# A change to a kernel

A Trainium2 kernel in raw Bass. Each change is traced through the code before it is run; then its result is given, and at the end why.

## The inputs

From the reference program:

~~~python
kernel_name = 'mk_audio_tower_d2_tok_audfeat2048_r4_93aef8'
~~~

The reference program's inputs, by name, type and shape:

~~~text
x: float32 [16, 750, 512]
L0_attn_W_dt_in: float32 [64, 512]
L0_attn_W_dt_out: float32 [512, 64]
L0_attn_b_dt_out: float32 [512]
L0_attn_W_B: float32 [16, 512]
L0_attn_W_C: float32 [16, 512]
L0_attn_D: float32 [512]
L0_attn_A_log: float32 [512, 16]
L0_ffn_w_gate: float32 [2048, 512]
L0_ffn_w_up: float32 [2048, 512]
L0_ffn_w_down: float32 [512, 2048]
L1_attn_W_in: float32 [512, 1536]
L1_attn_b_in: float32 [1536]
L1_attn_W_out: float32 [512, 512]
L1_attn_b_out: float32 [512]
L1_attn_gamma: float32 [512]
L1_attn_beta: float32 [512]
L1_ffn_W1: float32 [2048, 512]
L1_ffn_W2: float32 [512, 2048]
~~~

## The kernel

This version passes the check below. Parts that the changes do not touch are left out, as marked.

~~~python
import math
import numpy as np
import concourse.bass as bass
from concourse import mybir
from contextlib import ExitStack
# ... lines 6 to 12 stand in the diff
    AX = mybir.AxisListType.X
    BATCH, C3, D = x.shape
    SEQ = C3 // 3
    PAIRS = BATCH // 2
    TK = SEQ // 2
    NT = 4
    TOK = NT * TK
    P = 128
    KC = D // P
# ... lines 22 to 24 left out
    FF = w_gate.shape[0]
    FC = FF // P
# ... lines 27 to 32 left out
    SOFT_SCALE = 1.0 / math.sqrt(SEQ)
    RSQRT_SEED = 1597463007.0
# ... lines 35 to 40 stand in the diff
        def sb(name, shape, dt=fp32):
            return ctx.enter_context(nc.sbuf_tensor(name, shape, dt))
        def sem(name):
            return ctx.enter_context(nc.semaphore(name))
        gate8 = sb("gate8", [P, KC, FF], fp8)
        up8 = sb("up8", [P, KC, FF], fp8)
        down8 = sb("down8", [P, FC, D], fp8)
        win = sb("win", [P, KC, 3 * D])
        wout = sb("wout", [P, KC, D])
        wproj = sb("wproj", [P, KC, PJ])
        wdt = sb("wdt", [RANK, D])
        ident = sb("ident", [P, P])
        identb = sb("identb", [P, P], bf16)
        ones = sb("ones", [P, P])
        cosb = sb("cosb", [TK, 2, P])
        sinb = sb("sinb", [TK, 2, P])
        bkv = sb("bkv", [TK, 2 * D])
        bout = sb("bout", [TK, D])
# ... lines 59 to 76 left out
        rsum = sb("rsum", [P, KC])
        rinv = sb("rinv", [P, KC])
        u = sb("u", [P, KC, TOK])
        dt = sb("dt", [P, KC, TOK])
        yacc = sb("yacc", [P, KC, TOK])
        decay = sb("decay", [P, NA, GN, TOK])
        sx = sb("sx", [P, NBUF, GN, TOK])
        lg = sx[:, :, :, :].rearrange("p a b n -> p (a b) n")
        bb = sb("bb", [P, 2, GN, TOK])
        cb = sb("cb", [P, 2, GN, TOK])
        hB = sb("hB", [TK, NT, D])
        Z = sb("Z", [P, 4, D])
        X = sb("X", [P, 4, D])
        M = sb("M", [P, 2048])
        N = sb("N", [P, 2048])
        zB = Z[0:TK]
        pbuf = [Z[0:TK].rearrange("p a b -> p (a b)"), N[0:TK, :]]
        xq = X[:, 0:2, :].rearrange("p a b -> p (a b)").bitcast(bf16).rearrange("p (k t) -> p k t", k=KC)
        xT = X[:, :, 0:TOK]
        pq = M[0:TK, 0:1024].bitcast(bf16)
        zq = pq.rearrange("p (a b) -> p a b", a=NT)
        pT = M[:, 1024:2048].bitcast(bf16).rearrange("p (f t) -> p f t", f=FC)
        kv = [N[0:TK, n * 1024:(n + 1) * 1024].rearrange("p (a b) -> p a b", a=2) for n in range(2)]
        rot = [M[0:TK, n * 512:(n + 1) * 512].rearrange("p (a b) -> p a b", a=2) for n in range(2)]
        rt1 = M[0:TK, 1536:1792].rearrange("p (a b) -> p a b", a=2)
# ... lines 102 to 107 stand in the diff
        ob = X[0:TK]
        stT = sb("stT", [TK, 2, 6]); mvT = sb("mvT", [TK, 2, 2]); rT = sb("rT", [TK, 4, 2])
        stB = sb("stB", [TK, NT, 6]); mvB = sb("mvB", [TK, NT, 2]); rB = sb("rB", [TK, 4, 8])
        cB = sb("cB", [TK, 8, NT])
# ... lines 112 to 117 stand in the diff
        small_in = sem("small_in")
        wload = [sem(f"wload{n}") for n in range(2)]
        wfree = [sem(f"wfree{n}") for n in range(2)]
        wsum_pe, wmean_ps = sem("wsum_pe"), sem("wmean_ps")
# ... lines 122 to 127 stand in the diff
        et_ps, h_ps = sem("et_ps"), sem("h_ps")
        qkv_free = sem("qkv_free")
# ... lines 130 to 149 left out
        n_free = sem("n_free")
        m_free = sem("m_free")
        w1_in = [sem(f"w1_in{n}") for n in range(2)]
# ... lines 153 to 164 stand in the diff
                res.append(step)
                for n, stream in enumerate(streams):
# ... lines 167 to 173 left out
            for n, stream in enumerate(streams):
                res += [step for step, _ in stream[at_[n]:]]
# ... lines 176 to 184 left out
        def steps_b(t):
            out_ = []
            def b_(share, *steps):
                for step in steps:
                    out_.append((step, share))
# ... lines 190 to 193 left out
            for j in range(NT + 2):
# ... lines 195 to 202 left out
                if j < NT:
                    b_(AT_G, ("G", j, 2), ("G", j, 3), ("Gl", j))
                if 0 < j <= NT:
                    b_(AT_G, ("Qp", j - 1), ("Qc", j - 1))
# ... lines 207 to 213 left out
            b_(AT_X1, ("X1",))
            t_(("T_in", 1))
            b_(0, *[("X_t", c, 1) for c in range(KC)])
            for j in range(NT + 1):
                if j < NT:
                    b_(AT_KV, ("KV", j))
                if j > 0:
                    b_(0, ("KP", j - 1))
                if j == 1:
                    t_(("T_ln", 0), ("T_st", 0), ("T_c", 0))
            b_(AT_Q, ("Qt", 0))
            t_(("T_v", 1))
            b_(AT_Q, ("Qt", 1))
            t_(("T_s", 1, 0))
            b_(AT_Q, ("Qt", 2))
# ... lines 229 to 235 stand in the diff
            t_(("T_s", 1, 2), ("T_s", 1, 3))
            b_(AT_O, ("O", 1), ("O", 2))
# ... lines 238 to 243 stand in the diff
                f = g - AHEAD
                if g < FC:
                    b_(AT_H, ("H", g))
# ... lines 247 to 259 stand in the diff
            for n in range(STEPS):
                if n % KC == 0 and n // KC + 1 < GROUPS:
# ... lines 262 to 264 left out
                out_ += [(("SC", n), 1)]
            return out_
# ... lines 267 to 273 stand in the diff
            if t and b:
                head += [("T_in", 0), ("T_v", 0)]
            head += [("A_t", j) for j in range(NT)] + [("F_f",)]
            if t and b:
                head += [("T_s", 0, 0), ("T_s", 0, 1)]
            head = [step for step in head if (s if step[0][0] == "F" else b)]
            body = merge(steps_b(t), steps_s() if s else []) if b else \
                merge(steps_w(w), steps_s() if s else [], steps_t() if t else [])
            if not s:
                body = [step for step in body if step[0] != "HB"]
            tail = [] if b or not s else [("HB",)]
            for j in range(NT):
# ... lines 286 to 296 stand in the diff
                rnd(i + 2, i + 1, i)
            rnd(None, PAIRS - 1, PAIRS - 2)
            rnd(None, None, PAIRS - 1)
# ... lines 300 to 302 left out
        def _(sp):
            at = {}
# ... lines 305 to 309 left out
            for n in range(2):
                sp.sem_inc(w1_free[n], 1)
                sp.sem_inc(w2_free[n], 1)
            sp.sem_inc(out_st, 64)
            col = lambda v: v.rearrange("(c p) -> p c", p=P)
            loads = [(win[:, :, :], w_in.rearrange("(c p) n -> p c n", p=P)),
# ... lines 316 to 318 left out
                     (bkv[:, :], b_in[D:3 * D].partition_broadcast(TK)),
                     (bout[:, :], b_out.partition_broadcast(TK)),
                     (acoef[:, :, :], a_log.rearrange("(c p) n -> p c n", p=P)),
                     (dcol[:, :], col(d_skip)), (bdt[:, :], col(b_dt_out)), (bq[:, :], col(b_in[0:D])),
# ... lines 323 to 329 left out
            stage = [Z, X]
# ... lines 331 to 333 left out
            w2v = w2.rearrange("(c p) (f n) -> f p c n", p=P, f=FC)
# ... lines 335 to 339 left out
                sp.dma_start(stage[n % 2][:, :, :], views[n // 4][n % 4]).then_inc(wload[n % 2], 16)
# ... lines 341 to 350 stand in the diff
                sp.dma_start(stage[f % 2][:, 0, :], w1v[f]).then_inc(wt_in[f % 2], 16)
                sp.dma_start(stage[f % 2][:, 1, :].rearrange("p (c n) -> p c n", c=KC), w2v[f]).then_inc(wt_in[f % 2], 16)
                if f >= 1:
                    w_store(f - 1)
                if f == FC - 1:
                    w_store(f)
            def t_in(n):
                sp.wait_ge(qkv_free, 1)
                sp.sem_inc(qkv_free, -1)
                src = one(x.rearrange("(i b) (g p) n -> i b p g n", b=2, p=TK), at["t"])[:, n]
                sp.dma_start(qkv[0:TK, :, :], src.rearrange("a p g n -> (a p) g n")).then_inc(x_in, 16)
            def t_st(n):
                sp.wait_ge(h_sp, 1)
                sp.sem_inc(h_sp, -1)
                dst = one(h_dram, at["t"])[:, 2 * n:2 * n + 2].rearrange("a t p n -> p (a t) n")
# ... lines 366 to 369 left out
            def f_bc():
                sp.wait_ge(bc_sp, 1)
                sp.sem_inc(bc_sp, -1)
                sp.dma_start(one(bc_dram, at["s"]).rearrange("a r n -> (a r) n"), proj[RANK:PJ, :]).then_inc(bc_st, 16)
                sp.wait_ge(bc_st, 16)
                sp.sem_inc(bc_st, -16)
            def s_bc(g):
                sp.wait_ge(bc_free[g % 2], 1)
                sp.sem_inc(bc_free[g % 2], -1)
                for dst, r0 in ((bb, GN * g), (cb, NS + GN * g)):
                    src = one(bc_dram, at["s"])[:, r0:r0 + GN].rearrange("a r n -> (a r n)")
                    sp.dma_start(dst[:, g % 2].rearrange("p a n -> p (a n)"), src.partition_broadcast(P))\
                        .then_inc(bc_in[g % 2], 16)
            def load_hb():
                sp.wait_ge(n_free, 1)
                sp.sem_inc(n_free, -1)
                sp.dma_start(N[0:TK, :].rearrange("p (a b) -> p a b", a=NT), one(h_dram, at["s"]).rearrange("a t p n -> p (a t) n")).then_inc(hb_in, 16)
            def stream_w1(f):
                sp.wait_ge(w1_free[f % 2], 1)
                sp.sem_inc(w1_free[f % 2], -1)
# ... lines 390 to 403 stand in the diff
                dst = one(out.rearrange("(i b) (t p) n -> i (b t) p n", b=2, p=TK), at["b"])[:, j]
                sp.dma_start(dst.rearrange("a p n -> (a p) n"), ob[:, j, :]).then_inc(out_st, 16)
            walk(sp, {"T_in": t_in, "T_st": t_st, "F_bc": f_bc, "BC": s_bc, "HB": load_hb, "W1": stream_w1,
                      "W2": stream_w2, "OUT": store_out, "WM": w_piece, "WT": w_piece, "WL": w_lookup}, at)
            sp.wait_ge(out_st, 64)
        @block.tensor
        def _(pe):
            at = {}
            mm = nc.tensor.matmul
# ... lines 413 to 426 left out
            def w_sums():
# ... lines 428 to 431 left out
                mm(bank[2][:, 0:12], ones[:, :], wsum[:, :], start=True, stop=True).then_inc(wmean_ps, 1)
            def w_ternary(n):
                pe.wait_ge(tern_pe, 1)
                pe.sem_inc(tern_pe, -1)
                tern = M[:, 1024 * (n % 2):1024 * (n % 2) + 1024].bitcast(bf16)
# ... lines 437 to 443 left out
            def w_lookup(f):
                pe.wait_ge(wt_in[f % 2], 32)
                pe.sem_inc(wt_in[f % 2], -32)
                for half in range(2):
                    b = 2 + 2 * (f % 2) + half
                    pe.wait_ge(bank_free[b], 1)
                    pe.sem_inc(bank_free[b], -1)
# ... lines 451 to 456 stand in the diff
                for half in range(2):
                    pe.wait_ge(bank_free[half], 1)
                    pe.sem_inc(bank_free[half], -1)
                    for c in range(2):
                        for k in range(2):
                            sc = 2 * half + c
                            last = tr(bank[half][:, c * SEQ + k * TK:c * SEQ + (k + 1) * TK],
                                      qkv[0:TK, 4 + k, sc * P:(sc + 1) * P], ident[0:TK, 0:TK])
                    last.then_inc(vt_ps, 1)
            def t_s(n, c):
                pe.wait_ge(bank_free[c % 2], 1)
                pe.sem_inc(bank_free[c % 2], -1)
                for k in range(2):
                    last = mm(bank[c % 2][:, :], qkv[0:TK, k, c * P:(c + 1) * P], qkv[0:TK, 2 + k, :], start=k == 0, stop=k == 1)
                last.then_inc(sc_ps, 1)
            def t_e(n, c):
# ... lines 473 to 477 left out
                elif c > 1:
# ... lines 479 to 544 left out
            def quant_t(j):
                for half in range(2):
                    pe.wait_ge(pq_pe, 1)
                    pe.sem_inc(pq_pe, -1)
                    pe.wait_ge(bank_free[6 + half], 1)
                    pe.sem_inc(bank_free[6 + half], -1)
# ... lines 551 to 561 left out
            def x_t(c, which):
                if c == 0:
                    pe.wait_ge(z1_pe, 1)
                    pe.sem_inc(z1_pe, -1)
                pe.wait_ge(bank_free[6 + c % 2], 1)
                pe.sem_inc(bank_free[6 + c % 2], -1)
                for j in range(NT):
                    last = tr(bank[6 + c % 2][:, j * TK:(j + 1) * TK], zB[:, j, c * P:(c + 1) * P], ident[0:TK, 0:TK])
                last.then_inc(xt_ps, 1)
# ... lines 571 to 582 left out
            def col_sums():
# ... lines 584 to 587 left out
                for j in range(NT):
                    for k in range(KC):
                        o = (j // 2) * 2 * KC + k * 2 + j % 2
                        last = mm(bank[6][:, o:o + 1], prod[:, j, k * P:(k + 1) * P], n2[:, 0, j:j + 1], start=True, stop=True)
                last.then_inc(a_ps, 1)
            def q_t(c):
# ... lines 594 to 596 left out
                for k in range(KC):
                    last = mm(bank[b][:, 0:TOK], win[:, k, c * P:(c + 1) * P], xT[:, k, :], start=k == 0, stop=k == KC - 1)
                last.then_inc(q_ps, 1)
            def attn_out(j):
# ... lines 601 to 606 left out
                for k in range(KC):
                    last = mm(bank[b][0:TK, :], yT[:, k, j * TK:(j + 1) * TK], wout[:, k, :], start=k == 0, stop=k == KC - 1)
                last.then_inc(o_ps, 1)
            def ff_up(f):
# ... lines 611 to 613 left out
                pe.wait_ge(w1_in[f % 2], 16)
                pe.sem_inc(w1_in[f % 2], -16)
# ... lines 616 to 623 stand in the diff
                pe.sem_inc(w2_in[f % 2], -16)
                pe.wait_ge(af_pe, 1)
                pe.sem_inc(af_pe, -1)
                for j in range(NT):
# ... lines 628 to 639 stand in the diff
            A = nc.scalar.activation
            def self_done(n=1):
# ... lines 642 to 647 left out
            A(acoef[:, :, :], acoef[:, :, :], ACT.Exp).then_inc(act_link, 1)
# ... lines 649 to 652 left out
            A(wproj[:, :, :], bank[0][:, :].rearrange("p (c n) -> p c n", c=KC)[:, :, 0:PJ], ACT.Copy).then_inc(bank_free[0], 1)
            A(wdt[:, :], bank[1][0:RANK, :], ACT.Copy).then_inc(bank_free[1], 1)
            A(acoef[:, :, :], acoef[:, :, :], ACT.Copy, scale=-1.0).then_inc(act_link, 1)
            self_done()
            act.sem_inc(setup_sp, 1)
            def w_ternary(n):
                m, q = n // 4, n % 4
                for g in range(4):
# ... lines 661 to 666 left out
                    A(dst, src, ACT.Copy, saturate=False).then_inc(bank_free[2 + g], 1)
                act.sem_inc(tern_free, 1)
            def w_lookup(f):
                if f >= 2:
                    act.wait_ge(wt_evac, 1)
                    act.sem_inc(wt_evac, -1)
                for half in range(2):
                    act.wait_ge(wt_ps, 1)
                    act.sem_inc(wt_ps, -1)
                    A(M[:, 1024 * (f % 2) + half * D:1024 * (f % 2) + (half + 1) * D], bank[2 + 2 * (f % 2) + half][:, :], ACT.Copy)\
                        .then_inc(act_link, 1)
                act.wait_ge(act_link, 2)
                act.sem_inc(act_link, -2)
                act.sem_inc(bank_free[2 + 2 * (f % 2)], 1)
# ... lines 681 to 686 stand in the diff
            def t_v(n):
                for half in range(2):
                    act.wait_ge(vt_ps, 1)
                    act.sem_inc(vt_ps, -1)
                    A(vT[:, 2 * half:2 * half + 2, :].rearrange("p a n -> p (a n)"), bank[half][:, 0:TOK], ACT.Copy)\
                        .then_inc(bank_free[half], 1)
            def t_s(n, c):
                act.wait_ge(mx_act, 1)
                act.sem_inc(mx_act, -1)
                A(e[:, c, :], bank[c % 2][:, :], ACT.Exp, bias=nms[:, c:c + 1], scale=SOFT_SCALE,
                  accum_out=rsum[:, c:c + 1]).then_inc(e_exp, 1)
            def t_e(n, c):
                act.wait_ge(et_ps, 1)
                act.sem_inc(et_ps, -1)
                A(eT[:, c, :], bank[c % 2][:, :], ACT.Copy).then_inc(bank_free[c % 2], 1)
            def t_h(n, c):
# ... lines 703 to 706 left out
                A(z[:, 2 * n + c, :], bank[c][0:TK, :], ACT.Copy).then_inc(h_dve, 1)
            def f_z(c):
                act.wait_ge(zt_ps, 1)
                act.sem_inc(zt_ps, -1)
                A(u[:, c, :], bank[c % 2][:, 0:TOK], ACT.Copy).then_inc(bank_free[c % 2], 1)
            def f_p():
# ... lines 713 to 715 left out
                A(proj, bank[0][0:PJ, 0:TOK], ACT.Copy).then_inc(bank_free[0], 1)
            def f_d(c):
# ... lines 718 to 722 left out
                A(lg[:, c, :], bank[b][:, 0:TOK], ACT.Abs, bias=bdt[:, c:c + 1]).then_inc(act_side, 1)
                act.wait_ge(act_side, c + 1)
                act.sem_inc(bank_free[b], 1)
            def f_e():
                act.sem_inc(act_side, -KC)
                A(lg, lg, ACT.Exp, scale=-1.0).then_inc(act_link, 1)
                self_done()
                A(lg, lg, ACT.Ln, bias=1.0).then_inc(lg_dve, 1)
# ... lines 731 to 742 left out
            def a_t(j):
# ... lines 744 to 749 left out
                A(xq[:, :, j * TK:(j + 1) * TK], src, ACT.Copy).then_inc(bank_free[6 + j % 2], 1)
# ... lines 751 to 760 left out
            def gate_up(j, c):
                act.wait_ge(g_ps, 1)
                act.sem_inc(g_ps, -1)
                A(pbuf[j % 2][:, c * D:(c + 1) * D], bank[2 + 2 * (c % 2)][0:TK, :], ACT.Silu, scale=cB[:, 2, j:j + 1])\
# ... lines 765 to 772 left out
            def quant(j):
                act.wait_ge(k_act, 1)
                act.sem_inc(k_act, -1)
                for half in range(2):
                    v = pbuf[j % 2][:, half * 1024:(half + 1) * 1024]
                    A(v, v, ACT.Identity, scale=pc[:, 5, j:j + 1], bias=magic[0:TK, :]).then_inc(q_dve, 1)
            def quant_out(j):
                for half in range(2):
                    act.wait_ge(pt_ps, 1)
                    act.sem_inc(pt_ps, -1)
                    src = bankb[6 + half].rearrange("p (k n) -> p k n", n=P)[:, :, 0:TK]
                    A(pT[:, 8 * half:8 * half + 8, 0:TK], src, ACT.Copy).then_inc(bank_free[6 + half], 1)
            def x_t(c, which):
                act.wait_ge(xt_ps, 1)
                act.sem_inc(xt_ps, -1)
# ... lines 788 to 793 stand in the diff
                act.wait_ge(kv_act, 1)
                act.sem_inc(kv_act, -1)
                for o in range(2):
                    A(junk[:, :], kv[j % 2][:, o, :], ACT.Square, accum_out=n2[:, o, j:j + 1]).then_inc(act_link, 1)
                    self_done()
                act.sem_inc(nn_dve, 1)
            def ff_up(f):
                act.wait_ge(hf_ps, 1)
                act.sem_inc(hf_ps, -1)
                act.sem_inc(w1_free[f % 2], 1)
                A(hq[f % 4], bank[6 + f % 2][:, 0:TOK], ACT.Identity, scale=10.0, bias=magic[:, :]).then_inc(hq_dve, 1)
# ... lines 805 to 811 stand in the diff
                       "WL": w_lookup}, at)
        @block.vector
        def _(dve):
            at = {}
            V = nc.vector
            def link(ins):
                ins.then_inc(dve_link, 1)
                dve.wait_ge(dve_link, 1)
                dve.sem_inc(dve_link, -1)
            def rsqrt(w, y, t, between=()):
                between = list(between)
                def step(ins):
# ... lines 824 to 828 left out
                step(V.tensor_scalar(y.bitcast(i32), w.bitcast(i32), -0.5, RSQRT_SEED, ALU.mult, ALU.add))
                for _ in range(3):
                    step(V.scalar_tensor_tensor(t, y, -0.5, y, ALU.mult, ALU.mult))
                    step(V.tensor_tensor(t, t, w, ALU.mult))
                    step(V.scalar_tensor_tensor(y, t, 1.5, y, ALU.add, ALU.mult))
                assert not between
            def w_abs(n):
                dve.wait_ge(wload[n % 2], 16)
                dve.sem_inc(wload[n % 2], -16)
                link(V.tensor_reduce(wsum[:, n:n + 1], (Z, X)[n % 2][:, :, :].rearrange("p a b -> p (a b)"), AX, ALU.add,
                                     apply_absolute_value=True))
                dve.sem_inc(wfree[n % 2], 1)
            def w_means():
# ... lines 842 to 844 left out
                link(V.tensor_reduce(wmean[:, :], bank[2][:, 0:12].rearrange("p (a b) -> p a b", b=4), AX, ALU.add))
                dve.sem_inc(bank_free[2], 1)
                link(V.tensor_scalar(wmean[:, :], wmean[:, :], 1.0 / (FF * D), 1e-5, ALU.mult, ALU.max))
                link(V.reciprocal(wscale[:, :], wmean[:, :]))
            def w_ternary(n):
# ... lines 850 to 855 left out
                src = (Z, X)[n % 2][:, :, :].rearrange("p a b -> p (a b)")
                tern = M[:, 1024 * (n % 2):1024 * (n % 2) + 1024].bitcast(bf16)
                neg = N[:, 0:1024].bitcast(bf16)
                V.tensor_scalar(tern, src, wscale[:, m:m + 1], 0.5, ALU.mult, ALU.is_gt).then_inc(dve_link, 1)
                V.tensor_scalar(neg, src, wscale[:, m:m + 1], -0.5, ALU.mult, ALU.is_lt).then_inc(dve_link, 1)
# ... lines 861 to 863 left out
                link(V.tensor_tensor(tern, tern, neg, ALU.subtract))
                dve.sem_inc(tern_pe, 1)
# ... lines 866 to 872 stand in the diff
                link(V.tensor_reduce(nmx[:, c:c + 1], bank[c % 2][:, :], AX, ALU.max))
                V.tensor_scalar(nms[:, c:c + 1], nmx[:, c:c + 1], -SOFT_SCALE, None, ALU.mult).then_inc(mx_act, 1)
            def t_n(n, c):
                dve.wait_ge(e_exp, 1)
                dve.sem_inc(e_exp, -1)
                link(V.reciprocal(rinv[:, c:c + 1], rsum[:, c:c + 1]))
# ... lines 879 to 895 left out
            def t_c(n):
                dve.wait_ge(h_free, 1)
                dve.sem_inc(h_free, -1)
                for j in range(2):
                    V.tensor_scalar(z[:, 2 * n + j, :], z[:, 2 * n + j, :], mvT[:, j, 0:1], rT[:, 1, j:j + 1],
                                    ALU.subtract, ALU.mult).then_inc(dve_link, 1)
# ... lines 902 to 962 left out
            def centre(rcol):
                for j in range(NT):
                    V.tensor_scalar(zB[:, j, :], hB[:, j, :], mvB[:, j, 0:1], rB[:, 1, rcol + j:rcol + j + 1],
                                    ALU.subtract, ALU.mult).then_inc(dve_link, 1)
                dve.wait_ge(dve_link, NT)
                dve.sem_inc(dve_link, -NT)
            def ln_1():
                stats()
                link(V.tensor_scalar(rB[:, 0, 0:NT], mvB[:, :, 1], 1.0 + 1e-6, 1e-11, ALU.mult, ALU.add))
                def centred(j):
                    V.tensor_scalar(zB[:, j, :], hB[:, j, :], mvB[:, j, 0:1], None, ALU.subtract).then_inc(dve_side, 1)
                def largest(j):
                    dve.wait_ge(dve_side, j + 1)
                    V.tensor_reduce(cB[:, 0, j:j + 1], zB[:, j, :], AX, ALU.max, apply_absolute_value=True).then_inc(dve_side, 1)
# ... lines 977 to 989 left out
            def ln_3():
                for j in range(NT):
                    V.tensor_scalar(zB[:, j, :], zB[:, j, :], cB[:, 1, j:j + 1], MAGIC, ALU.mult, ALU.add).then_inc(dve_link, 1)
                for j in range(NT):
                    dve.wait_ge(dve_link, j + 1)
                    V.tensor_scalar(zq[:, j, :], zB[:, j, :], MAGIC, None, ALU.subtract).then_inc(zq_pe, 1)
# ... lines 996 to 1021 left out
            def quant(j):
                for half in range(2):
# ... lines 1024 to 1026 left out
                    V.tensor_scalar(pq[:, sl], pbuf[j % 2][:, sl], MAGIC, None, ALU.subtract).then_inc(pq_pe, 1)
# ... lines 1028 to 1063 left out
            def key_times_value(j):
                h = D // 2
                V.tensor_tensor(prod[:, j, h:D], kv[j % 2][:, 0, h:D], kv[j % 2][:, 1, h:D], ALU.mult).then_inc(dve_link, 1)
# ... lines 1067 to 1073 left out
            def col_sums():
# ... lines 1075 to 1078 left out
                dve.sem_inc(n_free, 1)
# ... lines 1080 to 1084 left out
            def q_t(c):
# ... lines 1086 to 1093 left out
            def attn_out(j):
# ... lines 1095 to 1100 left out
            def x2():
# ... lines 1102 to 1106 left out
            def ff_up(f):
# ... lines 1108 to 1110 left out
                link(V.tensor_scalar(hq[f % 4], hq[f % 4], MAGIC - 32768.0, MAGIC + 32767.0, ALU.max, ALU.min))
                V.tensor_scalar(hq[f % 4], hq[f % 4], MAGIC, None, ALU.subtract).then_inc(gl_act, 1)
            def final(j):
                if j == 0:
                    dve.wait_ge(yf_ps, 1)
                    dve.sem_inc(yf_ps, -1)
                    dve.sem_inc(w2_free[1], 1)
                link(V.tensor_tensor(ob[:, j, :], bank[2 + j][0:TK, :], hB[:, j, :], ALU.add))
                dve.sem_inc(bank_free[2 + j], 1)
# ... lines 1120 to 1126 stand in the diff
            G = nc.gpsimd
            def link(ins):
                ins.then_inc(pool_link, 1)
                pool.wait_ge(pool_link, 1)
                pool.sem_inc(pool_link, -1)
            pool.sem_inc(y_free, 1)
            link(G.memset(ident[:, :], 0.0))
            link(G.affine_select(out=ident[:, :], in_=ident[:, :], compare_op=ALU.not_equal, fill=1.0, base=0,
                                 pattern=[[-1, P]], channel_multiplier=1))
            link(G.tensor_copy(identb[:, :], ident[:, :]))
            link(G.memset(ones[:, :], 1.0))
            link(G.memset(magic[:, :], MAGIC))
            link(G.memset(decay[:, :, :, :], 0.0))
            pool.sem_inc(setup_pe, 1)
            def y_start():
# ... lines 1142 to 1145 left out
                for c in range(KC):
                    G.tensor_scalar(yacc[:, c, :], u[:, c, :], dcol[:, c:c + 1], None, ALU.mult).then_inc(pool_link, 1)
# ... lines 1148 to 1150 left out
            def reduce_states(n):
# ... lines 1152 to 1161 left out
            def add_bout():
# ... lines 1163 to 1167 left out
            def rotary(j):
# ... lines 1169 to 1173 left out
                pair = kv[j % 2][:, :, 0:D // 2].rearrange("p a (n two) -> p a n two", two=2)
                ro = rot[j % 2].rearrange("p a (n two) -> p a n two", two=2)
                x1, x2 = pair[:, :, :, 0], pair[:, :, :, 1]
                for first, second, op, o in ((x1, x2, ALU.subtract, 0), (x2, x1, ALU.add, 1)):
                    G.tensor_tensor(rt1, first, cs, ALU.mult).then_inc(pool_link, 1)
                    G.tensor_tensor(rt2, second, sn, ALU.mult).then_inc(pool_link, 1)
                    pool.wait_ge(pool_link, 2)
                    pool.sem_inc(pool_link, -2)
                    link(G.tensor_tensor(ro[:, :, :, o], rt1, rt2, op))
                pool.sem_inc(rot_dve, 1)
            def token_scale(j):
# ... lines 1185 to 1187 left out
                link(G.tensor_tensor(sc[:, 4, 0:2], ss[:, j, 0:2], ss[:, j, 2:4], ALU.add))
                link(G.tensor_tensor(w, sc[:, 4, 0:1], sc[:, 4, 1:2], ALU.add))
                link(G.tensor_scalar(w, w, 1.0 / FF, 1e-6, ALU.mult, ALU.add))
                link(G.tensor_scalar(y.bitcast(i32), w.bitcast(i32), -0.5, RSQRT_SEED, ALU.mult, ALU.add))
                for _ in range(3):
                    link(G.tensor_scalar(t, y, y, w, ALU.mult, ALU.mult))
                    link(G.tensor_scalar(t, t, -0.5, 1.5, ALU.mult, ALU.add))
                    link(G.tensor_tensor(y, y, t, ALU.mult))
                pool.wait_ge(m_pool, 1)
                pool.sem_inc(m_pool, -1)
# ... lines 1198 to 1204 stand in the diff
def kernel(**inputs):
    import numpy as _np
# ... lines 1207 to 1211 left out
    for name in _INS:
        a = _np.ascontiguousarray(inputs[name])
        arrays[f"in_{name}"] = a
        args.append(nc.dram_tensor(f"in_{name}", a.shape, _mybir.dt.from_np(a.dtype), kind="ExternalInput").ap())
    seq, rot = inputs["x"].shape[1] // 3, inputs["x"].shape[2] // 2
    inv = (1.0 / _np.float32(10000.0) ** (_np.arange(0, rot, 2, dtype=_np.float32) / _np.float32(rot))).astype(_np.float32)
    ang = _np.arange(seq, dtype=_np.float32)[:, None] * inv[None, :]
    for name, a in (("rot_cos", _np.cos(ang)), ("rot_sin", _np.sin(ang))):
        a = a.astype(_np.float32)
        arrays[name] = a
        args.append(nc.dram_tensor(name, a.shape, _mybir.dt.float32, kind="ExternalInput").ap())
    shape = (inputs["x"].shape[0], seq, inputs["x"].shape[2])
    args.append(nc.dram_tensor("out_0", shape, _mybir.dt.float32, kind="ExternalOutput").ap())
# ... lines 1225 to 1227 left out
~~~

## The check

Each version is built for the chip and then run in the instruction-level simulator with its race detector on. The run must end, and the outputs must be finite and agree with the reference within bounds. A version can fail by a data race, a semaphore race, a deadlock, NaN or inf, wrong values, a read of memory that it has not written, or a refusal by the build. The simulator fills memory that was never written with NaN and refuses most reads of bytes that still belong to an earlier tile. The race detector takes semaphore waits and drains, with what follows from them, as order. Queue order serves between TensorE's matmuls and transposes, except in the row-tile case below; on another engine it does not order a compute instruction's write after an earlier compute instruction's read, whatever the distance. It also counts as data races, when nothing orders them, two engines on one PSUM bank and 32-partition quadrant, reads included; two matmuls from different row tiles of one tiling mode into one bank and quadrant; and two Pool instructions in which different Q7 cores both read or both write the same 16 partitions, the cores being counted from each operand's start partition. A wait on an engine's compute instruction covers its earlier compute instructions. Most reads of SBUF or PSUM bytes last written under another tensor's name are refused, padding included.

## Change 1, to the kernel above

~~~diff
--- before.py
+++ after.py
@@ -6,7 +6,7 @@
 def audio_tower(nc, x, w_dt_in, w_dt_out, b_dt_out, w_b, w_c, d_skip, a_log,
                 w_gate, w_up, w_down, w_in, b_in, w_out, b_out, gamma, beta,
                 w1, w2, rot_cos, rot_sin, out):
-    fp32, bf16, i32 = mybir.dt.float32, mybir.dt.bfloat16, mybir.dt.int32
+    fp32, bf16, fp16, i32 = mybir.dt.float32, mybir.dt.bfloat16, mybir.dt.float16, mybir.dt.int32
     fp8 = mybir.dt.float8e4
     ALU = mybir.AluOpType
     ACT = mybir.ActivationFunctionType
@@ -35,6 +35,7 @@
     AT_G, AT_X1, AT_KV, AT_Q, AT_A1, AT_O, AT_X2, AT_H, AT_Y = 0.1, 1, 1, 0.5, 1, 1.5, 1, 0.5, 0.5
     h_dram = nc.dram_tensor("h_scratch", [PAIRS, NT, TK, D], fp32, kind="Internal").ap()
     bc_dram = nc.dram_tensor("bc_scratch", [PAIRS, 2 * NS, TOK], fp32, kind="Internal").ap()
+    wt16_dram = nc.dram_tensor("ffn_weights_fp16_scratch", [FC, P, 2 * D], fp16, kind="Internal").ap()
     wt_dram = nc.dram_tensor("ffn_weights_scratch", [FC, P, 2 * D], fp32, kind="Internal").ap()
     ctx = ExitStack()
     with ctx:
@@ -102,6 +103,12 @@
         rt2 = M[0:TK, 1792:2048].rearrange("p (a b) -> p a b", a=2)
         w1s = [M[:, n * D:(n + 1) * D] for n in range(2)]
         w2s = [M[:, (2 + n) * D:(3 + n) * D] for n in range(2)]
+        w1s16 = [M[:, n * 256:(n + 1) * 256].bitcast(fp16) for n in range(2)]
+        w2s16 = [M[:, (2 + n) * 256:(3 + n) * 256].bitcast(fp16) for n in range(2)]
+        x16 = [X[:, 2 * n:2 * n + 2, :].rearrange("p a b -> p (a b)").bitcast(fp16).rearrange("p (k t) -> p k t", k=KC)[:, :, 0:TOK]
+               for n in range(2)]
+        h16 = [[M[:, 1024 + 512 * n + 256 * part:1280 + 512 * n + 256 * part].bitcast(fp16)[:, 0:TOK] for part in range(2)]
+               for n in range(2)]
         prod = Z[0:TK]
         yT = Z[:, :, 0:TOK]
         hq = [Z[:, n, 0:TOK] for n in range(4)]
@@ -112,6 +119,7 @@
         pc = sb("pc", [TK, 8, 4]); ss = sb("ss", [TK, NT, 4]); n2 = sb("n2", [TK, 2, NT])
         acol = sb("acol", [P, 2, KC])
         pm = sb("pm", [TK, 4]); sc = sb("sc", [TK, 8, 4])
+        inexact = sb("inexact", [P, FC]); flag = sb("flag", [P, 1], i32)
         junk = sb("junk", [TK, D], bf16)
         bank = [ctx.enter_context(nc.psum_tensor(f"bank{n}", [P, 512], fp32)) for n in range(8)]
         bankb = [b[:, :].bitcast(bf16) for b in bank]
@@ -122,6 +130,8 @@
         tern_pe, tern_free, tr_ps = sem("tern_pe"), sem("tern_free"), sem("tr_ps")
         wt_in = [sem(f"wt_in{n}") for n in range(2)]
         wt_ps, wt_sb, wt_st, wt_evac = sem("wt_ps"), sem("wt_sb"), sem("wt_st"), sem("wt_evac")
+        wt_dve, wt16_sb, wt16_evac = sem("wt_dve"), sem("wt16_sb"), sem("wt16_evac")
+        flag_pe, flag_ps = sem("flag_pe"), sem("flag_ps")
         setup_pe, setup_sp, wproj_ps = sem("setup_pe"), sem("setup_sp"), sem("wproj_ps")
         x_in, vt_ps, sc_ps = sem("x_in"), sem("vt_ps"), sem("sc_ps")
         mx_act, e_exp = sem("mx_act"), sem("e_exp")
@@ -153,12 +163,15 @@
         w2_in = [sem(f"w2_in{n}") for n in range(2)]
         w1_free = [sem(f"w1_free{n}") for n in range(2)]
         w2_free = [sem(f"w2_free{n}") for n in range(2)]
+        xh_dve, g_out, hi_pool = sem("xh_dve"), sem("g_out"), sem("hi_pool")
+        y_link, h16_free = sem("y_link"), sem("h16_free")
         hf_ps, hq_dve, gl_act, af_pe, yf_ps = sem("hf_ps"), sem("hq_dve"), sem("gl_act"), sem("af_pe"), sem("yf_ps")
         out_sp, out_st = sem("out_sp"), sem("out_stored")
         dve_link, dve_side, act_side, act_link, pool_link = sem("dve_link"), sem("dve_side"), sem("act_side"), sem("act_link"), sem("pool_link")
         mul_b_done, scan_done, square_done = sem("mul_b_done"), sem("scan_done"), sem("square_done")
         bank_free = [sem(f"bank_free{n}") for n in range(8)]
         block = ctx.enter_context(nc.Block())
+        LOOKUP = (("begin",), ("end",))
         def merge(spine, *streams):
             res, at_, got = [], [0] * len(streams), [0.0] * len(streams)
             for step, *shares in spine:
@@ -229,7 +242,7 @@
             t_(("T_s", 1, 1))
             b_(AT_Q, ("Qt", 3))
             b_(AT_A1, ("A1",))
-            b_(0, ("W1", 0), ("W2", 0), ("W1", 1), ("W2", 1), ("HB",))
+            b_(0, ("HB",))
             b_(0, *[("Qv", c) for c in range(KC)])
             t_(("T_n", 1, 0), ("T_n", 1, 1))
             b_(AT_O, ("O", 0))
@@ -238,6 +251,7 @@
             t_(("T_n", 1, 2), ("T_n", 1, 3))
             b_(AT_O, ("O", 3))
             t_(*[("T_e", 1, c) for c in range(4)], ("T_h", 1, 0), ("T_h", 1, 1))
+            b_(0, LOOKUP[0], ("W1", 0), ("W2", 0), ("W1", 1), ("W2", 1))
             b_(AT_X2, ("X2",))
             b_(0, *[("X_t", c, 2) for c in range(KC)])
             for g in range(FC + AHEAD):
@@ -247,13 +261,14 @@
                     if g + 2 < FC:
                         b_(0, ("W1", g + 2))
                 if 0 <= f + 1 < FC:
-                    b_(0, ("Ge", f + 1))
+                    b_(0, ("Ge", f + 1), ("Hi", f + 1))
                 if f >= 0:
                     b_(AT_Y, ("Y2", f))
                     if f + 2 < FC:
                         b_(0, ("W2", f + 2))
                 if f == 1:
                     t_(("T_ln", 1), ("T_st", 1), ("T_c", 1))
+            b_(0, LOOKUP[1])
             return out_
         def steps_s():
             out_ = [(("BC", 0), 0)] + [(("E", k), 0) for k in range(2)]
@@ -267,7 +282,7 @@
         def steps_w(part):
             if part == 0:
                 return [(("WM", n), 1, 1) for n in range(12)] + [(("WS",), 1, 1)]
-            return [(("WT", n), 4, 4) for n in range(12)] + [(("WL", f), 2, 2) for f in range(FC)]
+            return [(("WT", n), 4, 4) for n in range(12)] + [(("WL", f), 2, 2) for f in range(FC)] + [(("WF",), 1, 1)]
         def order(t, s, b, w=None):
             head = [("F_z", 0), ("F_z", 1), ("A_l1",), ("F_z", 2), ("F_z", 3), ("F_p",), ("A_l2",)]
             head += [("F_d", c) for c in range(KC)] + [("F_bc",), ("A_l3",), ("F_e",)]
@@ -286,11 +301,25 @@
                 tail += ([("OUT", j)] if b else []) + ([("Y", j)] if s else [])
             return head + body + tail
         def walk(eng, emit, at):
+            def run(steps):
+                for step in steps:
+                    emit[step[0]](*step[1:])
             def rnd(t, s, b, w=None):
                 at["t"], at["s"], at["b"] = t, s, b
-                for step in order(t is not None, s is not None, b is not None, w):
-                    if step[0] in emit:
-                        emit[step[0]](*step[1:])
+                steps = [step for step in order(t is not None, s is not None, b is not None, w) if step[0] in emit or step in LOOKUP]
+                if b is None:
+                    run(steps)
+                    return
+                first, end = steps.index(LOOKUP[0]), steps.index(LOOKUP[1])
+                run(steps[:first])
+                exact = eng.value_load(flag[0:1, 0:1], min_val=0, max_val=1)
+                with eng.If(exact):
+                    at["exact"] = True
+                    run(steps[first + 1:end])
+                with eng.Else():
+                    at["exact"] = False
+                    run(steps[first + 1:end])
+                run(steps[end + 1:])
             rnd(0, None, None, 0)
             rnd(1, 0, None, 1)
             with eng.Fori(0, PAIRS - 2) as i:
@@ -341,10 +370,14 @@
             def w_store(f):
                 sp.wait_ge(wt_sb, 1)
                 sp.sem_inc(wt_sb, -1)
+                sp.wait_ge(wt16_sb, 1)
+                sp.sem_inc(wt16_sb, -1)
                 sp.dma_start(wt_dram[f], M[:, 1024 * (f % 2):1024 * (f % 2) + 1024]).then_inc(wt_st, 16)
-                sp.wait_ge(wt_st, 16)
-                sp.sem_inc(wt_st, -16)
+                sp.dma_start(wt16_dram[f], N[:, 512 * (f % 2):512 * (f % 2) + 512].bitcast(fp16)).then_inc(wt_st, 16)
+                sp.wait_ge(wt_st, 32)
+                sp.sem_inc(wt_st, -32)
                 sp.sem_inc(wt_evac, 1)
+                sp.sem_inc(wt16_evac, 1)
             def w_lookup(f):
                 sp.wait_ge(wfree[f % 2], 1)
                 sp.sem_inc(wfree[f % 2], -1)
@@ -390,14 +423,20 @@
                 if f < 2:
                     sp.wait_ge(m_free, 1)
                     sp.sem_inc(m_free, -1)
-                sp.dma_start(w1s[f % 2], wt_dram[f][:, 0:D]).then_inc(w1_in[f % 2], 16)
+                if at["exact"]:
+                    sp.dma_start(w1s16[f % 2], wt16_dram[f][:, 0:D]).then_inc(w1_in[f % 2], 16)
+                else:
+                    sp.dma_start(w1s[f % 2], wt_dram[f][:, 0:D]).then_inc(w1_in[f % 2], 16)
             def stream_w2(f):
                 sp.wait_ge(w2_free[f % 2], 1)
                 sp.sem_inc(w2_free[f % 2], -1)
                 if f < 2:
                     sp.wait_ge(m_free, 1)
                     sp.sem_inc(m_free, -1)
-                sp.dma_start(w2s[f % 2], wt_dram[f][:, D:2 * D]).then_inc(w2_in[f % 2], 16)
+                if at["exact"]:
+                    sp.dma_start(w2s16[f % 2], wt16_dram[f][:, D:2 * D]).then_inc(w2_in[f % 2], 16)
+                else:
+                    sp.dma_start(w2s[f % 2], wt_dram[f][:, D:2 * D]).then_inc(w2_in[f % 2], 16)
             def store_out(j):
                 sp.wait_ge(out_sp, 1)
                 sp.sem_inc(out_sp, -1)
@@ -451,6 +490,12 @@
                     for k in range(4):
                         last = tr(bank[b][:, k * P:(k + 1) * P], (Z, X)[f % 2][:, half, k * P:(k + 1) * P], ident[:, :])
                     last.then_inc(wt_ps, 1)
+            def w_flag():
+                pe.wait_ge(flag_pe, 1)
+                pe.sem_inc(flag_pe, -1)
+                pe.wait_ge(bank_free[2], 1)
+                pe.sem_inc(bank_free[2], -1)
+                mm(bank[2][:, 0:FC], ones[:, :], inexact[:, :], start=True, stop=True).then_inc(flag_ps, 1)
             def t_v(n):
                 pe.wait_ge(x_in, 16)
                 pe.sem_inc(x_in, -16)
@@ -616,8 +661,13 @@
                 pe.wait_ge(bank_free[6 + f % 2], 1)
                 pe.sem_inc(bank_free[6 + f % 2], -1)
                 for k in range(KC):
-                    last = mm(bank[6 + f % 2][:, 0:TOK], w1s[f % 2][:, k * P:(k + 1) * P], xT[:, k, :],
-                              start=k == 0, stop=k == KC - 1)
+                    if at["exact"]:
+                        for part in range(2):
+                            last = mm(bank[6 + f % 2][:, 0:TOK], w1s16[f % 2][:, k * P:(k + 1) * P], x16[part][:, k, :],
+                                      start=k + part == 0, stop=k + part == KC)
+                    else:
+                        last = mm(bank[6 + f % 2][:, 0:TOK], w1s[f % 2][:, k * P:(k + 1) * P], xT[:, k, :],
+                                  start=k == 0, stop=k == KC - 1)
                 last.then_inc(hf_ps, 1)
             def ff_down(f):
                 pe.wait_ge(w2_in[f % 2], 16)
@@ -628,12 +678,24 @@
                     if f == 0:
                         pe.wait_ge(bank_free[2 + j], 1)
                         pe.sem_inc(bank_free[2 + j], -1)
-                    last = mm(bank[2 + j][0:TK, :], hq[f % 4][:, j * TK:(j + 1) * TK], w2s[f % 2],
-                              start=f == 0, stop=f == FC - 1)
-                last.then_inc(yf_ps if f == FC - 1 else w2_free[f % 2], 1)
+                    if at["exact"]:
+                        for part in range(2):
+                            last = mm(bank[2 + j][0:TK, :], h16[f % 2][part][:, j * TK:(j + 1) * TK], w2s16[f % 2],
+                                      start=f + part == 0, stop=f + part == FC)
+                    else:
+                        last = mm(bank[2 + j][0:TK, :], hq[f % 4][:, j * TK:(j + 1) * TK], w2s[f % 2],
+                                  start=f == 0, stop=f == FC - 1)
+                if at["exact"] and FC - 4 <= f < FC - 2:
+                    last.then_inc(y_link, 1)
+                    pe.wait_ge(y_link, 1)
+                    pe.sem_inc(y_link, -1)
+                    pe.sem_inc(w2_free[f % 2], 1)
+                    pe.sem_inc(h16_free, 1)
+                else:
+                    last.then_inc(yf_ps if f == FC - 1 else w2_free[f % 2], 1)
             walk(pe, {"T_v": t_v, "T_s": t_s, "T_e": t_e, "T_h": t_h, "F_z": f_z, "F_p": f_p, "F_d": f_d, "Y": y_t,
                       "A_t": a_t, "G": gate_up, "Qp": quant_t, "Dn": down, "X_t": x_t, "KV": key_value, "A1": col_sums,
-                      "Qt": q_t, "O": attn_out, "H": ff_up, "Y2": ff_down, "WS": w_sums, "WT": w_ternary, "WL": w_lookup}, at)
+                      "Qt": q_t, "O": attn_out, "H": ff_up, "Y2": ff_down, "WS": w_sums, "WT": w_ternary, "WL": w_lookup, "WF": w_flag}, at)
         @block.scalar
         def _(act):
             at = {}
@@ -681,6 +743,7 @@
                 act.sem_inc(bank_free[3 + 2 * (f % 2)], 1)
                 act.sem_inc(wfree[f % 2], 1)
                 act.sem_inc(wt_sb, 1)
+                act.sem_inc(wt_dve, 1)
                 if f == FC - 1:
                     act.wait_ge(wt_evac, 2)
                     act.sem_inc(wt_evac, -2)
@@ -788,6 +851,8 @@
                 if which == 1:
                     A(xT[:, c, :], bank[6 + c % 2][:, 0:TOK], ACT.Identity, scale=gcol[:, c:c + 1], bias=bcol[:, c:c + 1])\
                         .then_inc(bank_free[6 + c % 2], 1)
+                elif at["exact"]:
+                    A(x16[0][:, c, :], bank[6 + c % 2][:, 0:TOK], ACT.Copy).then_inc(xh_dve, 1)
                 else:
                     A(xT[:, c, :], bank[6 + c % 2][:, 0:TOK], ACT.Copy).then_inc(bank_free[6 + c % 2], 1)
             def key_value(j):
@@ -805,7 +870,8 @@
             def gelu(f):
                 act.wait_ge(gl_act, 1)
                 act.sem_inc(gl_act, -1)
-                A(hq[f % 4], hq[f % 4], ACT.Gelu_apprx_tanh, scale=float(np.float32(0.1))).then_inc(af_pe, 1)
+                A(hq[f % 4], hq[f % 4], ACT.Gelu_apprx_tanh, scale=float(np.float32(0.1)))\
+                    .then_inc(g_out if at["exact"] else af_pe, 1)
             walk(act, {"T_v": t_v, "T_s": t_s, "T_e": t_e, "T_h": t_h, "F_z": f_z, "F_p": f_p, "F_d": f_d, "F_e": f_e, "E": decays,
                        "A_t": a_t, "G": gate_up, "Gl": gate_up_last, "Qb": quant,
                        "Qc": quant_out, "X_t": x_t, "KV": key_value, "H": ff_up, "Ge": gelu, "WT": w_ternary,
@@ -866,7 +932,43 @@
                 if n == 11:
                     dve.wait_ge(tern_free, 2)
                     dve.sem_inc(tern_free, -2)
-                    dve.sem_inc(n_free, 1)
+            def w_lookup(f):
+                dve.wait_ge(wt_dve, 1)
+                dve.sem_inc(wt_dve, -1)
+                if f >= 2:
+                    dve.wait_ge(wt16_evac, 1)
+                    dve.sem_inc(wt16_evac, -1)
+                whole = M[:, 1024 * (f % 2):1024 * (f % 2) + 1024]
+                half = N[:, 512 * (f % 2):512 * (f % 2) + 512].bitcast(fp16)
+                link(V.tensor_copy(half, whole))
+                link(V.tensor_tensor(N[:, 1024:2048], whole, half, ALU.subtract))
+                link(V.tensor_reduce(inexact[:, f:f + 1], N[:, 1024:2048], AX, ALU.max, apply_absolute_value=True))
+                dve.sem_inc(wt16_sb, 1)
+            def w_flag():
+                dve.wait_ge(wt16_evac, 2)
+                dve.sem_inc(wt16_evac, -2)
+                dve.sem_inc(n_free, 1)
+                link(V.tensor_scalar(inexact[:, :], inexact[:, :], 0.0, None, ALU.is_gt))
+                dve.sem_inc(flag_pe, 1)
+                dve.wait_ge(flag_ps, 1)
+                dve.sem_inc(flag_ps, -1)
+                link(V.tensor_reduce(rsum[:, 0:1], bank[2][:, 0:FC], AX, ALU.max))
+                dve.sem_inc(bank_free[2], 1)
+                link(V.tensor_scalar(flag[:, :], rsum[:, 0:1], 0.5, None, ALU.is_lt))
+            def x_t(c, which):
+                if which == 2 and at["exact"]:
+                    dve.wait_ge(xh_dve, 1)
+                    dve.sem_inc(xh_dve, -1)
+                    V.tensor_tensor(x16[1][:, c, :], bank[6 + c % 2][:, 0:TOK], x16[0][:, c, :], ALU.subtract)\
+                        .then_inc(bank_free[6 + c % 2], 1)
+            def upper(f):
+                if at["exact"]:
+                    dve.wait_ge(g_out, 1)
+                    dve.sem_inc(g_out, -1)
+                    if f >= FC - 2:
+                        dve.wait_ge(h16_free, 1)
+                        dve.sem_inc(h16_free, -1)
+                    V.tensor_copy(h16[f % 2][0], hq[f % 4]).then_inc(hi_pool, 1)
             def t_s(n, c):
                 dve.wait_ge(sc_ps, 1)
                 dve.sem_inc(sc_ps, -1)
@@ -1120,7 +1222,7 @@
                 dve.sem_inc(out_sp, 1)
             walk(dve, {"T_s": t_s, "T_n": t_n, "T_ln": t_ln, "T_c": t_c, "F_d": f_d, "F_f": f_f, "SC": scan, "Y": y_add,
                        "A_l1": ln_1, "A_l2": ln_2, "A_l3": ln_3, "G": gate_up, "Gl": quant_scale, "Qb": quant, "Dn": down, "X1": x1, "KV": key_value,
-                       "KP": key_times_value, "A1": col_sums, "WM": w_abs, "WS": w_means, "WT": w_ternary, "Qv": q_t, "O": attn_out, "X2": x2, "H": ff_up, "OUT": final}, at)
+                       "KP": key_times_value, "A1": col_sums, "WM": w_abs, "WS": w_means, "WT": w_ternary, "WL": w_lookup, "WF": w_flag, "X_t": x_t, "Hi": upper, "Qv": q_t, "O": attn_out, "X2": x2, "H": ff_up, "OUT": final}, at)
         @block.gpsimd
         def _(pool):
             at = {}
@@ -1198,7 +1300,12 @@
                 link(G.tensor_scalar(v, y, pc[:, 0, j:j + 1], 1e-5, ALU.mult, ALU.max))
                 link(G.tensor_scalar(cB[:, 4, j:j + 1], v, 1.0 / 127.0, wmean[0:TK, 2:3], ALU.mult, ALU.mult))
                 pool.sem_inc(c4_dve, 1)
-            walk(pool, {"Gl": token_scale, "F_p": y_start, "SC": reduce_states, "X1": add_bout, "KV": rotary}, at)
+            def lower(f):
+                if at["exact"]:
+                    pool.wait_ge(hi_pool, 1)
+                    pool.sem_inc(hi_pool, -1)
+                    G.tensor_tensor(h16[f % 2][1], hq[f % 4], h16[f % 2][0], ALU.subtract).then_inc(af_pe, 1)
+            walk(pool, {"Hi": lower, "Gl": token_scale, "F_p": y_start, "SC": reduce_states, "X1": add_bout, "KV": rotary}, at)
 _INS = ["x", "L0_attn_W_dt_in", "L0_attn_W_dt_out", "L0_attn_b_dt_out", "L0_attn_W_B", "L0_attn_W_C", "L0_attn_D",
         "L0_attn_A_log", "L0_ffn_w_gate", "L0_ffn_w_up", "L0_ffn_w_down", "L1_attn_W_in", "L1_attn_b_in",
         "L1_attn_W_out", "L1_attn_b_out", "L1_attn_gamma", "L1_attn_beta", "L1_ffn_W1", "L1_ffn_W2"]
~~~

### Trace

**1. Hunks in order.**
- Dtype `fp16`; DRAM scratch `wt16_dram` [FC, P, 2D].
- Views `w1s16`, `w2s16`, `h16` on M and `x16` on X; new tiles `inexact`, `flag`.
- Ten new semaphores; `LOOKUP` markers.
- `W1`/`W2` loads 0 and 1 move behind `LOOKUP[0]`; `Hi` is added after `Ge`; `WF` ends round 1's spine; `walk` emits the marked range twice, under `If` and `Else`.
- SP stores two weight copies, and its streams choose a copy.
- PE gains `w_flag` (bank 2), split matmuls and `y_link`.
- ACT gains `wt_dve`, `x16[0]` and `g_out`.
- DVE gains `w_lookup`, `w_flag`, `x_t`, `upper`; `n_free` moves to `w_flag`. Pool gains `lower`.

**2. Shapes.** The KC axis of `x16` comes from 1024 fp32 = 2048 fp16, so KC=4 gives t=512, cut to TOK. FC is 16, since `pT` has 2048 bf16 in tiles of P. `w1s16` lies in M columns 0..511, `w2s16` in 512..1023, `h16` in 1024..2047. The three do not overlap. Part 0 of `x16` is X[:,0:2] and part 1 is X[:,2:4]. Every view keeps its parent tensor's name. SBUF growth is 68 bytes, so the sum is skipped.

**3. Weight preparation.** Can DVE read M too early? ACT waits `act_link` 2 and then increments `wt_dve`; DVE waits on it. Can ACT overwrite M at f+2 while DVE still reads f? ACT waits `wt_evac`, which SP increments only after `wt16_sb`, which DVE increments after its last `link`. Can DVE overwrite its N half? `if f >= 2` waits `wt16_evac`: 14 waits plus the final 2 make 16, and SP increments 16 times. The two stores share `wt_st`, but the wait is for the full 32. N[:,0:1024] was `neg`, whose reader is linked in `w_ternary`.

**4. Cycle at the end of preparation?** SP's `WL` 15 issues its loads, stores 14, then waits for 15. ACT increments `wt_sb` and `wt_dve` before it waits `wt_evac` 2, and DVE's `WL` 15 needs only `wt_dve` and the eviction of 13. No cycle. `n_free` now comes after `wt16_evac` 2, and its consumer `HB` sits in that round's tail, later than `WF`.

**5. `w_flag`.** Every column of `inexact` is written for f=0..15 before the matmul, through `flag_pe`. Bank 2 is taken by `bank_free[2]` and returned after the linked reduce. The write to `rsum[:, 0:1]` is suspicious, because ACT writes that column by `accum_out` in `t_s` while attention steps are merged into this round. If `WF` precedes DVE's `T_s` c=0, `mx_act` orders it. If it follows `T_n` c=0, `e_exp` does. Between them it would lose a sum. The merge quotas and `steps_t` are left out. `WF` is the last of a spine with 81 units of share, so that narrow window is not shown to be hit. This stays as a risk.

**6. Who orders `flag` for five readers?** The flag write is linked on DVE. Before `LOOKUP[0]` in the first round with b, SP waits `n_free` for `HB`, which comes from `col_sums` on DVE, later in DVE's order. PE, ACT and Pool also consume DVE results in norm, quantization and key steps before that point. The flag is never rewritten. The 0/1 comparison converts to int32 0 or 1.

**7. Slicing in `walk`.** Both markers carry share 0 and survive the filter `step in LOOKUP`. All `W1`, `W2`, `X_t` with which=2, `H`, `Ge`, `Hi`, `Y2` lie between them. `x_t` with which=1 never reads `at["exact"]`, by the short circuit on DVE and the first arm on ACT. Each arm holds the same t and s steps, so semaphore totals agree.

**8. `x16`.** ACT copies bank 6+c%2 with `xh_dve`; DVE waits, reads the same bank, and frees it. One engine at a time uses the bank. Old PE readers of `xT` precede the transposes whose `xt_ps` ACT waits on. For c=3, `ff_up(0)` needs bank 7's release too; lines 611-613 are left out. ACT's visible `x_t` had no signal other than `bank_free`, and the same signal now comes from the later DVE instruction, so whatever wait used it still covers both parts.

**9. Accumulation flags.** In `ff_up`, k=0 part 0 starts; k=3 part 1 gives 4=KC and stops. In `ff_down`, f=0 part 0 starts and f=15 part 1 gives 16=FC. Both operands are fp16 in SBUF and output is fp32. Hi plus lo keeps about 22 bits. The clamp to -32768 and +32767 times 0.1 leaves at most 3277 for `h16`, inside fp16 range. The weights use this arm only if the difference is zero.

**10. `h16` reuse.** `upper(f)` overwrites what `ff_down(f-2)` read. At step g, DVE has handled `H` g, so PE's `ff_up(g)` has completed, and with it `ff_down(g-1-AHEAD)`. `Hi` is number g-AHEAD+1, so it needs exactly `ff_down(g-AHEAD-1)`. It is covered while g<16. The four `hq` slots and the explicit waits at f=14 and 15 fit AHEAD=3, whose line is left out. Those two waits consume `h16_free` from f=12 and 13, exactly the needed readers. `Y2` 12 comes at g=15, before `Hi` 14 at g=16; `Y2` 13 precedes `Hi` 15. No deadlock.

**11. Pool.** `lower` waits `hi_pool`, reads `hq` and part 0, writes part 1, all SBUF from partition 0; `af_pe` is attached. PE's read of part 0 is covered through Pool's wait. ACT's rewrite of `hq` follows `hf_ps` of f+4, later on PE than `ff_down(f)`, which waited `af_pe`. The Pool read is therefore over.

**12. `w2_free`.** For f=12, 13 PE waits `y_link` and then increments both; elsewhere the attached increment remains. f=15 still gives `yf_ps`. Counts equal the old ones.

**13. `m_free` with the new layout.** `W2` 0 now writes M[512:768], the place of `rot[1]`, where it once wrote from 1024. Normally SP has waited `n_free` from `col_sums`, after all `KP`. In the last round `HB` is absent, and only `m_free` orders it. If releases came piecemeal, the second wait could be too early. The increments stand in left-out lines, so no fault can be asserted. `h16`'s first write follows the gelu chain and is ordered after all rotary work.

**14. Weighing.** No certain fault appears in the printed lines. The residual risks are `rsum[:, 0:1]` in the merged round, `m_free` granularity in the last round, and builder support for the branches. The riskiest new access is `upper` writing `h16[f % 2][0]`; `dve.wait_ge(h16_free, 1)` closes it at the tail and the `H` chain before. The forecast is a pass, with a data race as the alternative.

Verdict before the run: it passes the check (chance of passing: 70 in 100).

### Result

The version passed the check.

## Why change 1 passed

A near version failed with a data race:

~~~text
RaceCondition: Single-core race (core 0)
WRITE(M) without proper synchronization with prior op READ(M) which is PE instruction #1243, but this WRITE is only synchronized with PE instructions through #1242.
Prior Instruction I-3426 :  PE Matmult out=[dt.float32@bank2_set:[[512, 125], [1, 512]]] in=[dt.float16@M_set+1024:[[4096, 128], [1, 512]], dt.float16@M_set+2048:[[4096, 128], [1, 125]]] start_tensor_calc=False stop_tensor_calc=False tile_size=(128, 128) tile_position=(0, 0) 
Current Instruction I-11977 : DVE TensorCopy out=[dt.float16@M_set+2048:[[4096, 128], [1, 500]]] in=[dt.float32@Z_set+1024:[[2048, 128], [1, 500]]]  update:S[hi_pool]++1
~~~

From that version to this one:

~~~diff
--- before.py
+++ after.py
@@ -165,4 +165,5 @@
         w2_free = [sem(f"w2_free{n}") for n in range(2)]
         xh_dve, g_out, hi_pool = sem("xh_dve"), sem("g_out"), sem("hi_pool")
+        y_link, h16_free = sem("y_link"), sem("h16_free")
         hf_ps, hq_dve, gl_act, af_pe, yf_ps = sem("hf_ps"), sem("hq_dve"), sem("gl_act"), sem("af_pe"), sem("yf_ps")
         out_sp, out_st = sem("out_sp"), sem("out_stored")
@@ -685,5 +686,12 @@
                         last = mm(bank[2 + j][0:TK, :], hq[f % 4][:, j * TK:(j + 1) * TK], w2s[f % 2],
                                   start=f == 0, stop=f == FC - 1)
-                last.then_inc(yf_ps if f == FC - 1 else w2_free[f % 2], 1)
+                if at["exact"] and FC - 4 <= f < FC - 2:
+                    last.then_inc(y_link, 1)
+                    pe.wait_ge(y_link, 1)
+                    pe.sem_inc(y_link, -1)
+                    pe.sem_inc(w2_free[f % 2], 1)
+                    pe.sem_inc(h16_free, 1)
+                else:
+                    last.then_inc(yf_ps if f == FC - 1 else w2_free[f % 2], 1)
             walk(pe, {"T_v": t_v, "T_s": t_s, "T_e": t_e, "T_h": t_h, "F_z": f_z, "F_p": f_p, "F_d": f_d, "Y": y_t,
                       "A_t": a_t, "G": gate_up, "Qp": quant_t, "Dn": down, "X_t": x_t, "KV": key_value, "A1": col_sums,
@@ -958,4 +966,7 @@
                     dve.wait_ge(g_out, 1)
                     dve.sem_inc(g_out, -1)
+                    if f >= FC - 2:
+                        dve.wait_ge(h16_free, 1)
+                        dve.sem_inc(h16_free, -1)
                     V.tensor_copy(h16[f % 2][0], hq[f % 4]).then_inc(hi_pool, 1)
             def t_s(n, c):
~~~

The riskiest place is the end of the `h16` ring, which has two slots. `upper(f)` overwrites what `ff_down(f-2)` reads. For earlier f the order comes for free: DVE has taken `hq_dve` of f+2, ACT took `hf_ps` of `ff_up(f+2)`, and on PE that follows `ff_down(f-2)`. At f=14 and 15 no such `ff_up` exists.

The near version shows the gap. Its write at fp16 offset 2048 is `h16[0][0]`, and its input `Z_set+1024` is `hq[2]`, so f is 2, 6, 10 or 14; only 14 lacks the `ff_up` chain, and the repair that passed adds waits only at f=14 and 15. The prior read on bank 2 takes `w2s16[0]` and the first 125 columns of `h16[0][0]`: likely the j=0, part 0 matmul of `ff_down(12)`. DVE was ordered only through #1242, likely the last matmul of `ff_up(15)`; the read is #1243.

Here PE waits `y_link` after the last matmul of f=12 and 13, then increments `h16_free`, and DVE takes one before each of its last two copies. The order follows from the code and the checker's rule that a wait on an engine's compute instruction covers its earlier compute instructions. The other arm has no `h16`, and its four `hq` slots are protected by `hf_ps` of f+4.

On a chip. No chip run of this version is shown, and a pass in the simulator leaves that open.

The trace in hindsight. The forecast was right. Step 10 decided it: it derived the `ff_up` chain, saw it stop while "g<16", and matched the two waits to f=12 and 13. AHEAD=3 was inferred from an unprinted line; the near message fits it. Step 8's remark about bank 7 before `ff_up(0)`, step 5's window for `rsum[:, 0:1]` and step 13's `m_free` releases rest on left-out lines. The pass shows no fault in any of them under the checker, though the last two were closed by the result and not by the trace.

To carry over. When a stage adds a ring with fewer slots than the buffer it copies, find which later step proves the old reader finished, and test the last trips: if that step no longer exists there, another order, here an explicit wait, is needed.
